# A change to a kernel

A Trainium2 kernel in raw Bass. Each change is traced through the code before it is run; then its result is given, and at the end why.

## The inputs

From the reference program:

~~~python
kernel_name = 'mk_gnn_preln_d4_gnn_r8_6a350a'
~~~

The reference program's inputs, by name, type and shape:

~~~text
x: float32 [6250, 128]
src: int32 [100000]
dst: int32 [100000]
L0_gnn_W1: float32 [3, 128, 128]
L0_gnn_b1: float32 [3, 128]
L0_gnn_W2: float32 [3, 128, 128]
L0_gnn_b2: float32 [3, 128]
L0_gnn_g: float32 [3, 2, 128]
L0_gnn_be: float32 [3, 2, 128]
L0_gnn_rm: float32 [3, 2, 128]
L0_gnn_rv: float32 [3, 2, 128]
L1_gnn_W_msg: float32 [128, 128]
L1_gnn_b_msg: float32 [128]
L1_gnn_W_att: float32 [256, 1]
L1_gnn_b_att: float32 [1]
L1_gnn_W_ih: float32 [384, 128]
L1_gnn_b_ih: float32 [384]
L1_gnn_W_hh: float32 [384, 128]
L1_gnn_b_hh: float32 [384]
L1_gnn_gamma: float32 [128]
L1_gnn_beta: float32 [128]
L2_gnn_enc_w1: float32 [128, 128]
L2_gnn_enc_b1: float32 [128]
L2_gnn_enc_w2: float32 [128, 128]
L2_gnn_enc_b2: float32 [128]
L2_gnn_conv_w: float32 [5, 128, 128]
L2_gnn_gru_wih: float32 [384, 128]
L2_gnn_gru_whh: float32 [384, 128]
L2_gnn_gru_bih: float32 [384]
L2_gnn_gru_bhh: float32 [384]
L2_gnn_dec_w1: float32 [128, 128]
L2_gnn_dec_b1: float32 [128]
L2_gnn_dec_w2: float32 [128, 128]
L2_gnn_dec_b2: float32 [128]
L3_gnn_W: float32 [128, 128]
L3_gnn_b: float32 [128]
~~~

## The kernel

This version passes the check below. Parts that the changes do not touch are left out, as marked.

~~~python
from collections import defaultdict
from contextlib import ExitStack, contextmanager
from dataclasses import dataclass
import numpy as np
import concourse.bass as bass
from concourse import mybir
F32 = mybir.dt.float32
BF16 = mybir.dt.bfloat16
U8 = mybir.dt.uint8
U16 = mybir.dt.uint16
I16 = mybir.dt.int16
F16 = mybir.dt.float16
# ... lines 13 to 20 left out
P = 128
NB = -(-N // P)
# ... lines 23 to 28 left out
SLOTS = 7
# ... lines 30 to 33 left out
PAIR = 2 * P
NCHUNK = (NB + 1) // 2
# ... lines 36 to 44 left out
MOST_BANKS = 7
FULL_P, FULL_K = divmod(N, NB)
THIRDS = [(0, 19), (19, 16), (35, 14)]
# ... lines 48 to 58 left out
TAKE_AT = 1
# ... lines 60 to 95 left out
RUN = 8
# ... lines 97 to 132 left out
        self.engine, self.sem, self.n = engine, sem, 0
# ... lines 134 to 143 left out
    def stage(self, source, target, bit, c0=0, c1=FREE):
# ... lines 145 to 147 left out
    def turn(self, source, target, bit, c0=0, c1=FREE, falls=True):
# ... lines 149 to 158 left out
def sort_edges(nc, net, src, dst, hot, loads, seen, factors):
    ps = net.ps
# ... lines 161 to 168 left out
    with ExitStack() as tmp, stage(nc, *names) as (block, s):
# ... lines 170 to 190 left out
        c0 = BG * WINDOW
# ... lines 192 to 194 left out
        twice_mean, apart, both, var = (moments[:, n, :] for n in range(4))
# ... lines 196 to 199 left out
        def _(e):
# ... lines 201 to 317 left out
            e.tensor_tensor(apart, half_means[0], half_means[1], ALU.subtract).then_inc(ch.sem, ch.up())
            e.tensor_tensor(both, half_sums[0], half_sums[1], ALU.add).then_inc(ch.sem, ch.up()); e.wait_ge(ch.sem, ch.n)
            e.scalar_tensor_tensor(apart, apart, 0.25, apart, ALU.mult, ALU.mult).then_inc(ch.sem, ch.up()); e.wait_ge(ch.sem, ch.n)
            e.scalar_tensor_tensor(var, both, 1.0 / P, apart, ALU.mult, ALU.add).then_inc(ch.sem, ch.up())
# ... lines 322 to 454 left out
def fill_counts(nc, net, count, hot, seen, stored, many):
    ps = net.ps
# ... lines 457 to 464 left out
    c0 = THIRD_PAIRS[EARLY][0] * PAIR
# ... lines 466 to 469 left out
    with ExitStack() as tmp, stage(nc, *names, held=stored) as (block, s):
        left = [scratch(nc, tmp, f"left{u}", [P, P, NCHUNK], BF16) for u in (0, 1)]
        apart = scratch(nc, tmp, "apart", [P, P // RUN, NCHUNK * RUN], I16)
# ... lines 473 to 493 left out
        def _(e):
            for k in range(NB + EARLY_LAG):
                u = k % 2
                if k < NB:
# ... lines 498 to 502 left out
                    e.tensor_tensor(apart[:, :, :], marks_by[:, :, :], of_block(codes_by, k % CODE_SLOTS, RUN), ALU.bitwise_xor).then_inc(s["apart"], 1)
                    e.tensor_tensor(left[u][:, :, :], orders_by[:, :, :], of_block(row_of, k, 1), ALU.is_equal).then_inc(s["left"], 1)
                    e.wait_ge(s["apart"], k + 1)
                    e.tensor_scalar(flat(right[u]), apart[:, :, :], 256.0, 256.0, ALU.min, ALU.subtract).then_inc(s["right"], 1)
# ... lines 507 to 536 left out
        def _(e):
            for k in range(NB + EARLY_LAG):
                u, j = k % 2, k - EARLY_LAG
                for g in range(groups):
                    bank = g % 2 * 2
# ... lines 542 to 573 left out
        def _(e):
            def spread(k):
                b0, b1, o = k * NCHUNK, (k + 1) * NCHUNK, k % CODE_SLOTS * codes_each
                if k >= CODE_SLOTS:
                    e.wait_ge(s["apart"], k - CODE_SLOTS + 1)
# ... lines 579 to 587 left out
            for k in range(NB):
# ... lines 589 to 595 left out
                for g in range(groups):
                    t0, t1 = PER * g, min(PER * g + PER, NCHUNK)
                    bank = g % 2 * 2
# ... lines 599 to 630 left out
def count_anything(nc, net, src, dst, count, more):
    ps = net.ps
# ... lines 633 to 635 left out
    with ExitStack() as ctx:
# ... lines 637 to 655 left out
        with ExitStack() as tmp, stage(nc, "pad", "edges", "ord", "zeros", "dve", "keys", "tr", "kout") as (block, s):
# ... lines 657 to 693 left out
            def _(e):
# ... lines 695 to 700 left out
                for weight, order in ((weights[0], order_i[:, 0:6, :]), (weights[1], order_i[:, 6:GROUP, :])):
                    e.tensor_scalar(weight, order, 0.0, float(FIRST_MARK), ALU.is_gt, ALU.mult).then_inc(ch.sem, ch.up())
                e.tensor_scalar(dump[:, :], dump_i[:, :], KEY_BASE, None, ALU.bitwise_or).then_inc(ch.sem, ch.up())
                e.wait_ge(ch.sem, ch.n)
                for weight in weights:
                    e.tensor_scalar(weight, weight, 1.0, None, ALU.add).then_inc(ch.sem, ch.up())
# ... lines 707 to 835 left out
class Net:
# ... lines 837 to 847 left out
        self.ps = ctx.enter_context(nc.psum_tensor("ps", [P, 8, 512], F32))
# ... lines 849 to 875 left out
        nc, ps = self.nc, self.ps
# ... lines 877 to 977 left out
    def messages(self, msg, w, bias, column_bias, column_out):
        nc, ps = self.nc, self.ps
        with ExitStack() as tmp, stage(nc, "passed", "dve", *pairs("cut"), credited=pairs("made", "taken")) as (block, s):
# ... lines 981 to 992 left out
            def _(e):
                with e.Fori(0, NSLAB) as i:
                    for u, (_, nb) in enumerate(PARTS):
                        e.wait_ge(s[f"cut{u}"], i + 1)
                        e.sem_inc(s["passed"])
                        e.wait_ge(s[f"taken{u}"], i + 1)
# ... lines 999 to 1005 left out
            def _(e):
                ch = Count(e, s["dve"])
                with e.Fori(0, NSLAB) as i:
                    for u, (b0, nb) in enumerate(PARTS):
# ... lines 1010 to 1020 left out
                        e.sem_inc(s[f"taken{u}"])
# ... lines 1022 to 1044 left out
    def sum_over(self, plane, w=None, add_self=False, load=(), prepare_act=None, prepare_dve=None):
        nc, ps = self.nc, self.ps
        turns = NB // SLOTS
        first = plane == 0
# ... lines 1049 to 1054 left out
        with ExitStack() as tmp, stage(nc, *names, credited=credited) as (block, s):
# ... lines 1056 to 1131 left out
            def _(e):
                def product(i, u):
# ... lines 1134 to 1141 left out
                    for b in range(PARTS[u][1]):
                        o = ps[:, SPARE, b * P:(b + 1) * P]
                        piece = part[u][:, b * P:(b + 1) * P]
# ... lines 1145 to 1177 left out
            def take(e, half, chunks):
                for g, (_, c0, n) in enumerate(WIDENERS[half]):
                    e.wait_ge(s[f"used{g}"], half * NB + NB + 1)
                    e.sem_inc(s["passed"])
                    for c in range(c0, c0 + n):
                        if c in chunks:
# ... lines 1184 to 1188 left out
                            elif add_self:
# ... lines 1190 to 1193 left out
            alone = add_self or not first
            shares = ([], range(MOST_BANKS)) if alone else (range(1, MOST_BANKS, 2), range(0, MOST_BANKS, 2))
            @block.scalar
            def _(e):
# ... lines 1198 to 1209 left out
                if first:
# ... lines 1211 to 1219 left out
            def _(e):
                def turn(t, kk, next_slab, half):
                    for j in range(SLOTS):
                        if first and isinstance(t, int) or next_slab:
# ... lines 1224 to 1237 left out
    def dense(self, source, layers, target, first_relu=False):
        nc, ps = self.nc, self.ps
        L = len(layers)
        credited = pairs(*[f"mm{n}_" for n in range(L)], *[f"act{n}_" for n in range(1, L + 1)])
        with stage(nc, "passed", "act", *pairs("act0_"), credited=credited) as (block, s):
# ... lines 1243 to 1246 left out
            def _(e):
                with e.Fori(0, NCH // 2) as i:
                    for n, (w, _, _, _) in enumerate(layers):
# ... lines 1250 to 1258 left out
            def _(e):
                ch = Count(e, s["act"])
                with e.Fori(0, NCH // 2) as i:
# ... lines 1262 to 1268 left out
                    for n, (_, func, scale, bias) in enumerate(layers):
# ... lines 1270 to 1283 left out
        nc, ps = self.nc, self.ps
# ... lines 1285 to 1351 left out
        nc, ps = self.nc, self.ps
# ... lines 1353 to 1370 left out
    def attend(self, msg, scores, source_scores, gate_room, plane=0):
        nc, ps = self.nc, self.ps
        turns = NB // SLOTS
        names = ["passed", f"used_cut{SLOTS - 1}"] + [f"{n}{j}" for n in ("cut", "slot") for j in range(SLOTS)]\
            + [f"{n}{c}" for n in ("gate", "weighed") for c in range(MOST_BANKS)]
        credited = [f"free{j}" for j in range(SLOTS)] + [f"used_cut{j}" for j in range(SLOTS - 1)]\
            + [f"{n}{c}" for n in ("out", "used") for c in range(MOST_BANKS)]
        with ExitStack() as tmp, stage(nc, *names, credited=credited) as (block, s):
            gate = gate_room
            piece = scratch(nc, tmp, "piece", [P, SLOTS, P])
# ... lines 1381 to 1385 left out
            def _(e):
                e.memset(gate[:, 0:P], 0.0).then_inc(cleared, 1)
                with e.Fori(0, 2) as half:
                    with e.Fori(0, turns) as kk:
                        for j in range(SLOTS):
                            e.wait_ge(s[f"used_cut{j}"], half * turns + kk + 1)
                            e.sem_inc(s["passed"])
                            e.tensor_copy(piece[:, j, :], msg[:, bass.ds(kk * (SLOTS * P) + j * P, P)])\
# ... lines 1394 to 1409 left out
            def _(e):
                for half in (0, 1):
                    last = len(MM_CHUNKS[half]) - 1
                    with e.Fori(0, turns) as kk:
                        for j in range(SLOTS):
# ... lines 1415 to 1417 left out
                            for c, (w0, size) in enumerate(MM_CHUNKS[half]):
                                w0, w1 = w0 // PAIR * PAIR, w0 + size
# ... lines 1420 to 1437 left out
            def _(e):
                for half in (0, 1):
# ... lines 1440 to 1444 left out
                    if half:
                        e.wait_ge(s[f"used{MOST_BANKS - 1}"], NB + 1)
                    with e.Fori(0, turns) as kk:
                        for j in range(SLOTS):
# ... lines 1449 to 1451 left out
                            for c, (w0, size) in enumerate(MM_CHUNKS[half]):
                                e.wait_ge(s[f"weighed{c}"], n + 1)
                                e.sem_inc(s["passed"])
                                ins = e.matmul(ps[:, c, 0:size], piece[:, j, :], gate[:, w0:w0 + size], start=False, stop=True,
# ... lines 1456 to 1461 left out
    def batch_norm(self, gamma, beta):
# ... lines 1463 to 1467 left out
        with ExitStack() as tmp, stage(nc, "passed", "dve", "stats", "root", "inv", "done") as (block, s):
# ... lines 1469 to 1489 left out
            def _(e):
# ... lines 1491 to 1493 left out
                with e.Fori(0, NSLAB) as i:
                    e.activation(self.hT[:, bass.ds(i * SLAB, SLAB)], self.hT[:, bass.ds(i * SLAB, SLAB)], ACT.Identity,
                                 scale=scale[:, 0:1], bias=shift[:, 0:1]).then_inc(s["done"], 1)
                e.wait_ge(s["done"], NSLAB)
    def finish(self, out):
        nc, ps = self.nc, self.ps
# ... lines 1500 to 1549 left out
class Decode:
    first: tuple
# ... lines 1552 to 1571 left out
class Leave:
    first: tuple
# ... lines 1574 to 1586 left out
class Out:
    weight: object
    out: object
@dataclass(frozen=True)
class Chunk:
    first: int
    blocks: int
    layer: int
    third: int
    at: int
    turn: int
    lane: int
    apart: int
# ... lines 1600 to 1604 left out
    def cols(self):
        return slice(self.first * P, (self.first + self.blocks) * P)
# ... lines 1607 to 1609 left out
class Flow:
    def __init__(self, net, layers, add_self=False, enter=None, given=()):
        self.net, self.layers, self.add_self, self.enter, self.given = net, layers, add_self, enter, given
        self.row_slots = ROW_SLOTS if enter is None else STEP_ROW_SLOTS
        self.gated = isinstance(layers[0], Gru)
        self.kinds = ["dense" if isinstance(l, list) else "leave" if isinstance(l, Leave) else "attend" if isinstance(l, Attend) else "out" if isinstance(l, Out) else "decode" if l.after else "gru"
                      for l in layers]
        self.parts = [(n, q) for n, kind in enumerate(self.kinds) for q in (ATTEND_PARTS if kind == "attend" else range(3))
                      if n or q not in given]
        self.total = len(self.parts) * NB
        self.plain = sum(self.kinds[n] != "attend" for n, _ in self.parts) * NB
        self.head, self.chunks = [], []
        self.need = [[0] * NB for _ in layers]
# ... lines 1623 to 1629 left out
        for third, (n, q) in [(-1, (0, q)) for q in given] + [*enumerate(self.parts)]:
            base, tail = (third + 1) * NB, third + 1 == len(self.parts)
            moves = n + 1 < len(layers) and self.kinds[n] in ("dense", "gru")
            for j, (b, nb) in enumerate(self.chunk_blocks(q)):
                spaced = 2 if tail else LEAVE_EVERY[q] if self.kinds[n] == "leave" else EVERY
                at = base + (TAKE_AT + 1 if tail else 1) + spaced * j
                made += n + 1 < len(layers) and not moves
                moved += moves
                late = 1 + sum(c.layer == n for c in self.chunks)
                turn = late if self.kinds[n] == "attend" else len(self.chunks) + 1
                self.chunks.append(Chunk(b, nb, n, third, at, turn, j % 2 if tail else 0, int(tail and j > 0),
# ... lines 1641 to 1648 left out
        for c in self.head + self.chunks:
            if c.layer + 1 < len(layers):
                if c.layer < 0:
                    self.turning[c.product].append(c)
                    self.products = c.made
                for b in range(c.first, c.first + c.blocks):
                    if c.moved:
                        self.shuffled[c.layer + 1, b] = c
# ... lines 1657 to 1662 stand in the diff
        return sum(c.at < g for c in self.chunks if self.kinds[c.layer] == "leave")
    def blocks_upto(self, c):
        return sum(d.blocks for d in self.chunks if d.layer == c.layer and d.late <= c.late)
    def entering_at(self, g):
        return [self.entering[g]] if g in self.entering else []
    def step(self, c):
        return self.layers[c.layer].gru if self.kinds[c.layer] == "attend" else self.layers[c.layer]
    def steps_of(self, kind):
        return [c for c in self.chunks if self.kinds[c.layer] == kind]
    def gated_due(self, g):
        return [c for c in self.starting[g] if self.kinds[c.layer] in ("gru", "decode", "attend")]
    def part_of(self, third):
        return self.parts[third][1]
    def weighed_upto(self, g, c):
        first = self.plain // NB
        return sum(NB * len(SUMS[self.part_of(t)]) for t in range(first, g // NB)) + g % NB * len(SUMS[self.part_of(g // NB)]) + c + 1
    @staticmethod
    def chunk_blocks(q):
        b0, n = THIRDS[q]
# ... lines 1682 to 1684 left out
    def takes(self, third):
        n = len(SUMS[self.part_of(third)])
        return (range(n), range(0)) if self.add_self and self.kinds[self.parts[third][0]] != "attend" else (range(0, n, 2), range(1, n, 2))
    def taken(self, third, upto):
        done = [sum(len(self.takes(t)[i]) for t in range(third)) for i in (0, 1)]
        return [done[i] + sum(c < upto for c in self.takes(third)[i]) for i in (0, 1)]
    def run(self):
        net, nc, ps = self.net, self.net.nc, self.net.ps
        total, plain, gated, layers = self.total, self.plain, self.gated, self.layers
        L = 0 if gated else len(layers[0])
        final = layers[-1].out if self.kinds[-1] == "out" else None
# ... lines 1696 to 1699 left out
        dense = sum(self.kinds[c.layer] == "dense" for c in self.chunks)
        last_third = len(self.parts)
        SOURCE = 7
        names = [f"row{j}" for j in range(row_slots)] + [
            "high", "hi", "lo", "wide_act", "wide_dve", "used", "summed", "took_dve", "took_act", "product", "kept",
            "first", "second", "mid", "gates", "rz", "pre", "new", "next", "dve", "gated", "gate", "weighed", "attended",
            "hidden", "relu", "decoded", "biased", "opened", "spread", "pool", "scaled", "biases", "last", "done", "store",
            "measured", "power", "factors", "normal", "turned", "added", "seen", "rooted", "even", "back", "plain",
            "coded", "code", "encoded", "entered", "squares", "moved0", "moved1", "w_turned", "w_cut", "w_made", "w_kept", *[f"lv_{n}" for n in LEAVE if leaving]]
        with ExitStack() as tmp, stage(nc, *names) as (block, s):
# ... lines 1710 to 1713 left out
            room = [[scratch(nc, tmp, f"room{i}{u}", [P, PAIR]) for u in (0, 1)] for i in range(3 if gated or leaving else 1)]
            if final is not None:
                mid = [scratch(nc, tmp, f"mid{u}", [P, PAIR]) for u in (0, 1)]
            squares = mid if final is not None else [scratch(nc, tmp, f"squares{u}", [P, PAIR]) for u in (0, 1)]
            bn = self.enter.bn if self.enter is not None else layers[-1].bn if attends else None
# ... lines 1719 to 1738 left out
            def piece(layer, k, dt=F32):
# ... lines 1740 to 1742 left out
                whole = source(layer, c.first, c.blocks).bitcast(dt)
                return whole.rearrange("p (i k b) -> p i k b", i=SQUARES, b=SQUARE)[:, :, k - c.first, :]
            def like(tile, layer, k):
                return tile.rearrange("p (i b) -> p i b", b=SQUARE) if (layer, k) in self.shuffled else tile
            def sums_at(q, c):
                w0, size = SUMS[q][c]
                o = THIRDS[q][0] * P + w0 - (P if q == 0 else 0)
                return slice(o, o + size)
            def weights(g, c, whole=False):
                w0, size = SUMS[self.part_of(g // NB)][c]
                c0 = (self.weighed_upto(g, c) - 1) % GATE_SLOTS * 512
                lead = w0 % PAIR
# ... lines 1755 to 1764 left out
            def store(e, q, turn=0, turns=1):
# ... lines 1766 to 1768 left out
                for i, group in enumerate(groups):
# ... lines 1770 to 1773 left out
                    e.wait_ge(s["done"], at)
# ... lines 1775 to 1782 left out
            def _(e):
                for g in range(total):
                    n, q, k = self.where(g)
                    if g >= row_slots:
                        if g - row_slots < plain:
# ... lines 1788 to 1792 left out
                    e.dma_start(rows[:, g % row_slots, 0:nt * PAIR], net.count[k * P:(k + 1) * P, t0 * PAIR:(t0 + nt) * PAIR])\
                        .then_inc(s[f"row{g % row_slots}"], 16)
                    for c in self.moving[g - row_slots]:
# ... lines 1796 to 1798 left out
                        kept = source(c.layer + 1, c.first, c.blocks).rearrange("p (i x) -> p i x", i=SQUARES)
# ... lines 1800 to 1802 left out
                    if final is not None and n + 1 == len(layers) and k == STORE_AT and q == 2:
                        store(e, 0)
                e.wait_ge(s["wide_act"], plain)
                e.wait_ge(s["wide_dve"], plain)
# ... lines 1807 to 1812 left out
            def _(e):
# ... lines 1814 to 1820 left out
                for g in self.steps:
# ... lines 1822 to 1845 left out
                    if not 0 <= g < plain:
# ... lines 1847 to 1858 left out
                    for c in self.due(g - CHAIN["bias"], "decode"):
                        e.wait_ge(s["kept"], c.made)
                        x = net.xN[:, c.cols].rearrange("p (b f) -> p b f", f=P)
                        e.tensor_tensor(x, x, along(layers[c.layer].after.next_bias, c.blocks), ALU.add).then_inc(s["biases"], 1)
            @block.tensor
            def _(e):
# ... lines 1865 to 1868 left out
                for g in self.steps:
# ... lines 1870 to 1874 left out
                    if 0 <= g < total:
                        n, q, k = self.where(g)
                        weighing = g >= plain
# ... lines 1878 to 1884 left out
                        for c, (w0, size) in enumerate(SUMS[q]):
# ... lines 1886 to 1895 left out
                            if k == 0 and g:
                                dve, act = self.taken(g // NB - 1, c + 1)
# ... lines 1898 to 1912 left out
                    for c in self.entering_at(g - ENTER["turned"]):
# ... lines 1914 to 1916 left out
                        if c.made > 3:
                            e.wait_ge(s["plain"], c.made - 3)
# ... lines 1919 to 1921 left out
                    for c in self.entering_at(g - ENTER["back"]):
                        e.wait_ge(s["even"], c.made)
                        if c.made > 1:
                            e.wait_ge(s["plain"], c.made - 1)
                        e.wait_ge(s["added"], min(c.made + 2, len(self.head)))
                        for b in range(c.blocks):
                            ins = e.transpose(ps[:, 5, PAIR + b * P:PAIR + (b + 1) * P], room[1][c.made % 2][:, b * P:(b + 1) * P],
                                              net.ident[:, :])
                        ins.then_inc(s["back"], 1)
                    for c in self.entering_at(g - ENTER["coded"]):
                        e.wait_ge(s["plain"], c.made)
# ... lines 1933 to 1938 left out
                    for c in self.entering_at(g - ENTER["encoded"]):
# ... lines 1940 to 1942 left out
                        e.matmul(ps[:, 6, PAIR:PAIR + c.size], self.enter.dense[1][0], mid[c.made % 2][:, 0:c.size], start=True, stop=True)\
                            .then_inc(s["encoded"], 1)
                    for c in self.due(g - LEAVE["first"], "leave"):
                        dve, _ = self.taken(c.third, MOST_BANKS)
# ... lines 1947 to 1952 left out
                        e.matmul(ps[:, 4, 0:c.size], layers[c.layer].first[0], net.aggT[:, c.cols], start=True, stop=True)\
                            .then_inc(s["lv_first"], 1)
                    for c in self.due(g - LEAVE["second"], "leave"):
# ... lines 1956 to 1960 left out
                        for b in range(c.blocks):
                            ins = e.matmul(ps[:, 5, b * P:(b + 1) * P], room[0][c.late % 2][:, b * P:(b + 1) * P],
                                           layers[c.layer].second[0], start=True, stop=True)
# ... lines 1964 to 1973 left out
                    for c in self.due(g - LEAVE["message"], "leave"):
# ... lines 1975 to 1977 left out
                        for b in range(c.blocks):
                            ins = e.matmul(ps[:, 7, b * (D + 1):(b + 1) * (D + 1)], net.hT[:, (c.first + b) * P:(c.first + b + 1) * P],
                                           layers[c.layer].message[0], start=True, stop=True)
                        ins.then_inc(s["lv_message"], 1)
                    for c in self.due(g - LEAVE["score"], "leave"):
                        e.wait_ge(s["lv_state"], c.late)
                        e.wait_ge(s["lv_relu"], self.leaves_before(g + 1))
                        if c.late > 1:
                            e.wait_ge(s["lv_scored"], c.late - 1)
                        e.matmul(ps[:, 4, 0:c.size], layers[c.layer].target, net.hT[:, c.cols], start=True, stop=True)\
                            .then_inc(s["lv_score"], 1)
# ... lines 1989 to 2008 stand in the diff
                            if self.enter is not None and c.turn == 1:
                                e.wait_ge(s["w_kept"], self.enter.steps)
                            if attends and c.turn == 1:
                                e.wait_ge(s["lv_shift"], len(leaves))
                                e.wait_ge(s["lv_state"], len(leaves))
                            if c.turn > 1 + c.apart:
                                e.wait_ge(s["rz"], 2 * (c.turn - 1 - c.apart))
                                e.wait_ge(s["pre"], c.turn - 1 - c.apart)
                            for g_ in (0, 1):
                                o = ps[:, bank, g_ * PAIR:g_ * PAIR + c.size]
                                e.matmul(o, gates_of(c)[g_], net.aggT[:, c.cols], start=True, stop=False)
                                e.matmul(o, gru.w_state[g_], net.hT[:, c.cols], start=False, stop=True)
                            e.matmul(ps[:, bank + 1, PAIR:PAIR + c.size], gru.w_state[2], net.hT[:, c.cols], start=True, stop=True)
                            e.matmul(ps[:, bank + 1, 0:c.size], gates_of(c)[2], net.aggT[:, c.cols], start=True, stop=True)\
                                .then_inc(s["gates"], 1)
                        else:
                            if c.turn > 1 + c.apart:
                                e.wait_ge(s["mid" if L > 1 else "next"], c.turn - 1 - c.apart)
                            e.matmul(ps[:, bank, 0:c.size], layers[c.layer][0][0], net.aggT[:, c.cols], start=True, stop=True)\
                                .then_inc(s["first"], 1)
                    for c in self.starting[g - 1] if L > 1 else ():
                        if self.kinds[c.layer] in ("leave", "attend"):
                            continue
                        e.wait_ge(s["mid"], c.turn)
                        if c.turn > 1 + c.apart:
                            e.wait_ge(s["next"], c.turn - 1 - c.apart)
                        e.matmul(ps[:, 1 if c.lane else 6, 0:c.size], layers[c.layer][1][0], room[0][c.turn % 2][:, 0:c.size],
                                 start=True, stop=True).then_inc(s["second"], 1)
                    for c in self.due(g - CHAIN["hidden"], "decode"):
# ... lines 2038 to 2041 left out
                        e.matmul(ps[:, SOURCE, 0:c.size], layers[c.layer].after.first[0], net.hT[:, c.cols], start=True, stop=True)\
                            .then_inc(s["hidden"], 1)
                    for c in self.due(g - CHAIN["decoded"], "decode"):
                        e.wait_ge(s["relu"], c.late)
                        for b in range(c.blocks):
                            ins = e.matmul(ps[:, SOURCE, PAIR + b * P:PAIR + (b + 1) * P], mid[c.late % 2][:, b * P:(b + 1) * P],
                                           layers[c.layer].after.second[0], start=True, stop=True)
                        ins.then_inc(s["decoded"], 1)
                    for c in self.turning[g]:
# ... lines 2051 to 2053 left out
                        for b in range(c.blocks):
                            o = ps[:, SOURCE, b * P:(b + 1) * P]
                            piece = net.hT[:, (c.first + b) * P:(c.first + b + 1) * P]
                            ins = e.transpose(o, piece, net.ident[:, :])
                        ins.then_inc(s["product"], 1)
            def take(e, third, mine, name):
                q = self.part_of(third)
                before = sum(len(SUMS[self.part_of(t)]) - 1 for t in range(third))
                for c in mine:
                    if self.kinds[self.parts[third][0]] == "attend":
                        e.wait_ge(s["attended"], self.weighed_upto((third + 1) * NB - 1, c))
                    elif c + 1 < len(SUMS[q]):
                        e.wait_ge(s["summed"], before + c + 1)
                    else:
                        e.wait_ge(s["used"], (third + 1) * NB)
                    o, size = sums_at(q, c), SUMS[q][c][1]
                    if self.add_self and self.kinds[self.parts[third][0]] != "attend":
                        ins = e.tensor_tensor(net.aggT[:, o], ps[:, c, 0:size], net.hT[:, o], ALU.add)
                    elif name == "took_act":
# ... lines 2073 to 2077 left out
            def _(e):
# ... lines 2079 to 2083 left out
                for g in self.steps:
# ... lines 2085 to 2087 left out
                    if plain <= g < total:
                        n, q, k = self.where(g)
                        e.wait_ge(s["lv_sent"], self.need[n][k])
                        if g == plain:
                            e.wait_ge(s["high"], plain)
                            e.wait_ge(s["lo"], plain)
                        if k == 0:
                            e.wait_ge(s["lv_scored"], max(d.late for d in leaves if self.part_of(d.third) == q))
                        for c, (w0, size) in enumerate(SUMS[q]):
                            piece = self.weighed_upto(g, c)
                            if piece > GATE_SLOTS:
                                e.wait_ge(s["attended"], piece - GATE_SLOTS)
                            e.activation(weights(g, c), layers[n].target_scores[:, sums_at(q, c)], ACT.Sigmoid,
                                         bias=layers[n].source_scores[:, k:k + 1]).then_inc(s["gate"], 1)
                    if 0 <= g < plain:
                        n, q, k = self.where(g)
                        e.wait_ge(s["high"], g + 1)
                        if g >= CUT_SLOTS:
                            e.wait_ge(s["used"], g - CUT_SLOTS + 1)
                        e.copy(hi[:, g % CUT_SLOTS, :], high[:, g % CUT_SLOTS, :].bitcast(F32)).then_inc(s["hi"], 1)
                        e.wait_ge(s[f"row{g % row_slots}"], g // row_slots * 16 + 16)
# ... lines 2109 to 2115 stand in the diff
                        bank, u = 0 if c.lane else 5, c.turn % 2
                        if c.layer >= 0 and self.kinds[c.layer] in ("out", "leave"):
                            continue
                        if c in self.gated_due(behind):
                            e.wait_ge(s["gates"], c.turn)
                            if c.turn > 2:
                                e.wait_ge(s[passed], c.turn - 2)
                            elif attends:
                                e.wait_ge(s["lv_second"], len(leaves))
                                e.wait_ge(s["lv_seen"], NB)
                            for i in (0, 1):
                                e.activation(room[i][u][:, 0:c.size], ps[:, bank, i * PAIR:i * PAIR + c.size], ACT.Sigmoid,
                                             bias=self.step(c).b_sum[i]).then_inc(s["rz"], 1)
                        else:
                            _, func, scale, bias = layers[c.layer][0]
                            e.wait_ge(s["first"], c.turn)
# ... lines 2132 to 2134 left out
                            e.activation(out, ps[:, bank, 0:c.size], func, scale=scale, bias=bias)\
                                .then_inc(s["mid" if L > 1 else "next"], 1)
                    for c in self.starting[behind - 1]:
                        u = c.turn % 2
                        if c.layer >= 0 and self.kinds[c.layer] in ("out", "leave"):
# ... lines 2140 to 2144 left out
                        elif L > 1:
                            _, func, scale, bias = layers[c.layer][1]
                            e.wait_ge(s["second"], c.turn)
                            e.activation(net.hT[:, c.cols], ps[:, 1 if c.lane else 6, 0:c.size], func, scale=scale, bias=bias)\
# ... lines 2149 to 2155 left out
                    for c in self.entering_at(g - ENTER["plain"]):
# ... lines 2157 to 2159 left out
                        e.activation(room[2][c.made % 2][:, 0:c.size], ps[:, 5, PAIR:PAIR + c.size], ACT.Relu).then_inc(s["plain"], 1)
# ... lines 2161 to 2166 left out
                    for c in self.entering_at(g - ENTER["entered"]):
                        _, func, _, bias = self.enter.dense[1]
                        e.wait_ge(s["encoded"], c.made)
                        e.activation(net.hT[:, c.cols], ps[:, 6, PAIR:PAIR + c.size], func, bias=bias).then_inc(s["entered"], 1)
                    for c in self.due(g - LEAVE["relu"], "leave"):
                        _, func, scale, bias = layers[c.layer].first
# ... lines 2173 to 2179 left out
                    for c in self.due(g - LEAVE["even"], "leave"):
# ... lines 2181 to 2184 left out
                        for b in range(c.blocks):
                            ins = e.activation(room[2][u][:, b * P:(b + 1) * P], net.xN[:, (c.first + b) * P:(c.first + b + 1) * P],
# ... lines 2187 to 2191 left out
                    for c in self.due(g - LEAVE["scored"], "leave"):
                        e.wait_ge(s["lv_score"], c.late)
                        e.copy(layers[c.layer].target_scores[:, c.cols], ps[:, 4, 0:c.size]).then_inc(s["lv_scored"], 1)
                    for c in self.due(g - CHAIN["relu"], "decode"):
# ... lines 2196 to 2198 left out
                        e.activation(mid[c.late % 2][:, 0:c.size], ps[:, SOURCE, 0:c.size], ACT.Relu,
                                     bias=layers[c.layer].after.first[1]).then_inc(s["relu"], 1)
# ... lines 2201 to 2203 left out
                    for c in self.due(g - CHAIN["kept"], "decode"):
                        u = c.late % 2
                        e.wait_ge(s["scaled"], c.late)
                        for b in range(c.blocks):
                            ins = e.activation(source(c.layer + 1, c.first + b), net.xN[:, (c.first + b) * P:(c.first + b + 1) * P],
# ... lines 2209 to 2212 left out
                elif final is None:
# ... lines 2214 to 2218 left out
            def _(e):
                ch = Count(e, s["dve"])
                for g in self.steps:
                    if plain <= g < total:
                        n, q, k = self.where(g)
                        e.wait_ge(s[f"row{g % row_slots}"], g // row_slots * 16 + 16)
                        for c, (w0, size) in enumerate(SUMS[q]):
                            c0, c1 = w0 // PAIR * PAIR, w0 + size
# ... lines 2227 to 2230 left out
                    if 0 <= g < plain:
# ... lines 2232 to 2235 left out
                        elif q == 0 and self.need[n][k]:
                            e.wait_ge(s["kept"], self.need[n][k])
                        if g >= CUT_SLOTS:
                            e.wait_ge(s["hi"], g - CUT_SLOTS + 1)
                        e.tensor_scalar(like(high[:, g % CUT_SLOTS, :], n, k), piece(n, k, I32), HIGH_BITS, None, ALU.bitwise_and)\
                            .then_inc(s["high"], 1)
                        e.wait_ge(s[f"row{g % row_slots}"], g // row_slots * 16 + 16)
                        if g >= WIDE_SLOTS:
                            e.wait_ge(s["used"], g - WIDE_SLOTS + 1)
                        widen(e.tensor_copy, g, BY_ACT[q], THIRD_PAIRS[q][1] * PAIR).then_inc(s["wide_dve"], 1)
# ... lines 2246 to 2252 stand in the diff
                            bank, u = 0 if c.lane else 5, c.turn % 2
                            r, pre = room[0][u][:, 0:c.size], room[2][u][:, 0:c.size]
                            e.wait_ge(s["rz"], 2 * c.turn)
                            if attends and c.turn <= 2:
                                e.wait_ge(s["lv_turned"], len(leaves))
                            e.scalar_tensor_tensor(pre, ps[:, bank + 1, PAIR:PAIR + c.size], self.step(c).b_state[2], r,
                                                   ALU.add, ALU.mult).then_inc(ch.sem, ch.up())
                            e.wait_ge(ch.sem, ch.n)
                            e.tensor_tensor(pre, ps[:, bank + 1, 0:c.size], pre, ALU.add).then_inc(s["pre"], 1)
                        for c in self.gated_due(g - WIDE_SLOTS - 2):
# ... lines 2263 to 2267 left out
                            if self.kinds[c.layer] == "attend":
                                e.tensor_tensor(h, h, new, ALU.add).then_inc(s[passed], 1)
                                e.wait_ge(s[passed], c.turn)
                                for b in range(c.first, c.first + c.blocks):
# ... lines 2272 to 2276 left out
                            elif self.kinds[c.layer] == "gru":
# ... lines 2278 to 2288 left out
                    for c in self.entering_at(g - ENTER["even"]):
# ... lines 2290 to 2293 left out
                        for b in range(c.blocks):
                            ins = e.tensor_scalar(room[1][u][:, b * P:(b + 1) * P], net.xN[:, (c.first + b) * P:(c.first + b + 1) * P],
                                                  mv[u][:, b, 0:1], inv[u][:, b:b + 1], ALU.subtract, ALU.mult)
                        ins.then_inc(s["even"], 1)
                    for c in self.entering_at(g - ENTER["added"]):
# ... lines 2299 to 2302 left out
                        for b in range(c.blocks):
                            e.bn_stats(stats[u][:, b, :], net.xN[:, (c.first + b) * P:(c.first + b + 1) * P]).then_inc(ch.sem, ch.up())
# ... lines 2305 to 2307 left out
                    for c in self.turning[g - WIDE_SLOTS] if self.enter is not None else ():
                        if c.layer < 0:
                            e.wait_ge(s["product"], c.made)
                            e.tensor_copy(source(0, c.first, c.blocks), ps[:, SOURCE, 0:c.size]).then_inc(s["kept"], 1)
                    for c in self.due(g - CHAIN["biased"], "decode"):
                        e.wait_ge(s["decoded"], c.late)
                        e.tensor_tensor(mid[c.late % 2][:, 0:c.size].rearrange("p (b f) -> p b f", f=P),
                                        ps[:, SOURCE, PAIR:PAIR + c.size].rearrange("p (b f) -> p b f", f=P),
                                        along(layers[c.layer].after.second[1], c.blocks), ALU.add).then_inc(s["biased"], 1)
                    for c in self.due(g - CHAIN["scaled"], "decode"):
# ... lines 2318 to 2321 left out
                        e.tensor_tensor(net.xN[:, c.cols], net.xN[:, c.cols], mid[u][:, 0:c.size], ALU.add).then_inc(ch.sem, ch.up())
                        e.wait_ge(ch.sem, ch.n)
                        for b in range(c.blocks):
                            e.bn_stats(stats[u][:, b, :], net.xN[:, (c.first + b) * P:(c.first + b + 1) * P]).then_inc(ch.sem, ch.up())
                        e.wait_ge(ch.sem, ch.n)
                        for b in range(c.blocks):
                            e.bn_aggr(mv[u][:, b, :], stats[u][:, b, :]).then_inc(s["spread"], 1)
                    for c in self.due(g - WIDE_SLOTS, "out"):
# ... lines 2330 to 2336 stand in the diff
                        e.tensor_tensor(room[1][u][:, 0:c.size].rearrange("p (b f) -> p b f", f=P),
                                        ps[:, 5, 0:c.size].rearrange("p (b f) -> p b f", f=P),
                                        along(layers[c.layer].second[1], c.blocks), ALU.add).then_inc(s["lv_shift"], 1)
                        e.wait_ge(s["lv_shift"], c.late)
                        e.scalar_tensor_tensor(net.xN[:, c.cols], room[1][u][:, 0:c.size], 0.0, net.xN[:, c.cols], ALU.max, ALU.add)\
                            .then_inc(ch.sem, ch.up())
                        e.wait_ge(ch.sem, ch.n)
                        for b in range(c.blocks):
                            e.bn_stats(stats[u][:, b, :], net.xN[:, (c.first + b) * P:(c.first + b + 1) * P]).then_inc(ch.sem, ch.up())
# ... lines 2346 to 2350 left out
                    for c in self.due(g - LEAVE["sent"], "leave"):
                        made = ps[:, 7, 0:c.blocks * (D + 1)].rearrange("p (b f) -> p b f", f=D + 1)
                        _, row, column = layers[c.layer].message
                        e.wait_ge(s["lv_message"], c.late)
                        e.tensor_scalar(layers[c.layer].source_scores[:, c.first:c.first + c.blocks].rearrange("p (b a) -> p b a", a=1),
                                        made[:, :, D:D + 1], column, None, ALU.add).then_inc(ch.sem, ch.up())
                        e.tensor_tensor(layers[c.layer].messages[:, c.cols].rearrange("p (b f) -> p b f", f=P), made[:, :, 0:D],
# ... lines 2358 to 2362 left out
                if final is not None:
                    e.wait_ge(s["done"], self.chunks[-1].late)
def program(nc, a, out):
    count = nc.dram_tensor("count", [NP, ROW], U8, kind="Internal").ap()
    more = nc.dram_tensor("more", [(PLANES - 1) * NP, ROW], U8, kind="Internal").ap()
    with ExitStack() as ctx:
# ... lines 2369 to 2428 left out
        def factor_work(ch, n):
# ... lines 2430 to 2434 left out
            elif n == 1:
                e.tensor_tensor(t, scale, scale, ALU.mult).then_inc(ch.sem, ch.up())
                e.tensor_tensor(b1s[:, :], b1i[:, :], b1h[:, :], ALU.add).then_inc(ch.sem, ch.up())
            elif n == 2:
                e.scalar_tensor_tensor(t, var, LN_EPS, t, ALU.add, ALU.mult).then_inc(ch.sem, ch.up())
                e.tensor_tensor(b2s[:, :], b2i[:, :], b2h[:, :], ALU.add).then_inc(ch.sem, ch.up())
            elif n == 3:
                e.tensor_scalar(t, t, -0.5, 1.5, ALU.mult, ALU.add).then_inc(ch.sem, ch.up())
            elif n == 4:
                e.tensor_tensor(scale, scale, t, ALU.mult).then_inc(ch.sem, ch.up())
            elif n == 5:
                e.tensor_tensor(scale, scale, gain, ALU.mult).then_inc(ch.sem, ch.up())
            elif n == 6:
                e.tensor_tensor(shift, shift, mean, ALU.subtract).then_inc(ch.sem, ch.up())
            elif n == 7:
                e.tensor_tensor(fifth, fifth, scale, ALU.mult).then_inc(ch.sem, ch.up())
            elif n == 8:
                e.tensor_tensor(shift, shift, scale, ALU.mult).then_inc(ch.sem, ch.up())
            elif n == 9:
                e.tensor_tensor(last_shift[:, :], shift, last, ALU.add).then_inc(ch.sem, ch.up())
            elif n == 10:
                e.reciprocal(bn[:, 1, :], bn[:, 0, :]).then_inc(ch.sem, ch.up()); e.wait_ge(ch.sem, ch.n)
                e.tensor_tensor(bn[:, 2, :], bn[:, 1, :], bn[:, 1, :], ALU.mult).then_inc(ch.sem, ch.up())
            elif n == 11:
                e.scalar_tensor_tensor(bn[:, 2, :], fourth, LN_EPS, bn[:, 2, :], ALU.add, ALU.mult).then_inc(ch.sem, ch.up()); e.wait_ge(ch.sem, ch.n)
                e.tensor_scalar(bn[:, 2, :], bn[:, 2, :], -0.5, 1.5, ALU.mult, ALU.add).then_inc(ch.sem, ch.up())
            elif n == 12:
                e.tensor_tensor(bn[:, 1, :], bn[:, 1, :], bn[:, 2, :], ALU.mult).then_inc(ch.sem, ch.up())
                e.tensor_tensor(bn[:, 3, :], vec[:, 0, :], vec[:, 3, :], ALU.subtract).then_inc(ch.sem, ch.up())
            elif n == 13:
# ... lines 2465 to 2546 left out
~~~

## The check

Each version is built for the chip and then run in the instruction-level simulator with its race detector on. The run must end, and the outputs must be finite and agree with the reference within bounds. A version can fail by a data race, a semaphore race, a deadlock, NaN or inf, wrong values, a read of memory that it has not written, or a refusal by the build. The simulator fills memory that was never written with NaN and refuses most reads of bytes that still belong to an earlier tile. The race detector takes semaphore waits and drains, with what follows from them, as order. Queue order serves between TensorE's matmuls and transposes, except in the row-tile case below; on another engine it does not order a compute instruction's write after an earlier compute instruction's read, whatever the distance. It also counts as data races, when nothing orders them, two engines on one PSUM bank and 32-partition quadrant, reads included; two matmuls from different row tiles of one tiling mode into one bank and quadrant; and two Pool instructions in which different Q7 cores both read or both write the same 16 partitions, the cores being counted from each operand's start partition. A wait on an engine's compute instruction covers its earlier compute instructions. Most reads of SBUF or PSUM bytes last written under another tensor's name are refused, padding included.

## Change 1, to the kernel above

~~~diff
--- before.py
+++ after.py
@@ -1657,6 +1657,12 @@
                     self.need[c.layer + 1][b] = c.late if c.layer >= 0 and self.kinds[c.layer] == "leave" else c.made
         self.entering = {c.at: c for c in self.head} if enter is not None else {}
         self.steps = range(-ahead - 2 * (enter is not None), self.chunks[-1].at + LAG + WIDE_SLOTS + 1)
+    def take_at(self, g):
+        return 0 if g // NB * NB == self.plain else TAKE_AT
+    @staticmethod
+    def last_room(c):
+        j = (c.first - THIRDS[2][0]) // 2
+        return 4 + j // 2, j % 2 * PAIR
     def due(self, g, kind):
         return [c for c in self.starting[g] if c.layer >= 0 and self.kinds[c.layer] == kind]
     def leaves_before(self, g):
@@ -1989,20 +1995,24 @@
                     for c in self.starting[g]:
                         if c.layer >= 0 and self.kinds[c.layer] == "leave":
                             continue
+                        ending = self.kinds[c.layer] == "out" and c.third + 1 == last_third
                         if c.third >= 0:
-                            dve, act = self.taken(c.third, MOST_BANKS)
+                            dve, act = self.taken(c.third, (c.first - THIRDS[2][0]) // 4 + 1 if ending else MOST_BANKS)
                             e.wait_ge(s["took_dve"], dve)
                             if act:
                                 e.wait_ge(s["took_act"], act)
                         bank = 0 if c.lane else 5
                         if c.layer >= 0 and self.kinds[c.layer] == "out":
-                            if c.late > 1 + c.apart:
-                                e.wait_ge(s["done"], c.late - 1 - c.apart)
-                            else:
+                            if not ending and c.late > 1:
+                                e.wait_ge(s["done"], c.late - 1)
+                            elif ending and not c.apart:
+                                e.wait_ge(s["done"], c.late - 1)
+                            elif not ending:
                                 e.wait_ge(s["rz"], 2 * (c.turn - 1))
+                            bank, c0 = self.last_room(c) if ending else (bank, 0)
                             for b in range(c.blocks):
                                 piece = net.aggT[:, (c.first + b) * P:(c.first + b + 1) * P]
-                                ins = e.matmul(ps[:, bank, b * P:(b + 1) * P], piece, layers[c.layer].weight, start=True, stop=True)
+                                ins = e.matmul(ps[:, bank, c0 + b * P:c0 + (b + 1) * P], piece, layers[c.layer].weight, start=True, stop=True)
                             ins.then_inc(s["last"], 1)
                         elif c in self.gated_due(g):
                             gru = self.step(c)
@@ -2109,7 +2119,7 @@
                         if g >= WIDE_SLOTS:
                             e.wait_ge(s["used"], g - WIDE_SLOTS + 1)
                         widen(e.copy, g, 0, BY_ACT[q]).then_inc(s["wide_act"], 1)
-                    if g >= NB and g % NB == TAKE_AT and g // NB <= last_third:
+                    if g >= NB and g % NB == self.take_at(g) and g // NB <= last_third:
                         take(e, g // NB - 1, self.takes(g // NB - 1)[1], "took_act")
                     behind = g - WIDE_SLOTS
                     for c in self.starting[behind]:
@@ -2246,7 +2256,7 @@
                         e.wait_ge(s["high"], g + 1)
                         e.tensor_tensor(like(lo[:, g % CUT_SLOTS, :], n, k), piece(n, k), like(high[:, g % CUT_SLOTS, :].bitcast(F32), n, k),
                                         ALU.subtract).then_inc(s["lo"], 1)
-                    if g >= NB and g % NB == TAKE_AT and g // NB <= last_third:
+                    if g >= NB and g % NB == self.take_at(g) and g // NB <= last_third:
                         take(e, g // NB - 1, self.takes(g // NB - 1)[0], "took_dve")
                     if gated or attends:
                         for c in self.gated_due(g - WIDE_SLOTS):
@@ -2330,7 +2340,8 @@
                         x = net.xN[:, c.cols]
                         e.wait_ge(s["last"], c.late)
                         e.wait_ge(s["biases"], c.late)
-                        e.tensor_tensor(x, ps[:, 0 if c.lane else 5, 0:c.size], x, ALU.add).then_inc(s["done"], 1)
+                        bank, c0 = self.last_room(c) if c.third + 1 == last_third else (5, 0)
+                        e.tensor_tensor(x, ps[:, bank, c0:c0 + c.size], x, ALU.add).then_inc(s["done"], 1)
                     for c in self.due(g - LEAVE["shift"], "leave"):
                         u = c.late % 2
                         e.wait_ge(s["lv_second"], c.late)
~~~

### Trace

**Step 1. The hunks.**
- Hunk 1 adds `take_at(g)`, which gives 0 in the third that starts at `self.plain` and `TAKE_AT` = 1 elsewhere. It also adds `last_room(c)`, which gives a PSUM bank `4 + j // 2` and a column `j % 2 * PAIR`, with PAIR = 256.
- Hunk 2 (TensorE) adds `ending`. It lowers the `took_dve`/`took_act` thresholds for ending chunks, rewrites the waits on `done` and `rz`, and sends ending products to banks 4 to 7.
- Hunk 3 (ScalarE) and hunk 4 (VectorE) move the step of `take` to `take_at(g)`.
- Hunk 5 (VectorE) reads the ending product from the new bank and column, and increments `done`.

**Step 2. Indices of `last_room`.** `THIRDS[2]` is (35, 14), so the third covers blocks 35 to 48. With two blocks per chunk the firsts are 35, 37, ..., 47 and j runs 0 to 6. The splitting code of `chunk_blocks` is left out. The division by 2 and the `PAIR` widths agree with two blocks.
- j=0: bank 4, column 0.
- j=1: bank 4, column 256.
- j=2: bank 5, column 0.
- j=3: bank 5, column 256.
- j=6: bank 7, column 0.

Each product is 256 fp32 wide and ends at column 512 at most, so every matmul stays inside one 2 KiB bank. No access is out of bounds. VectorE takes one PSUM input and one SBUF input, `x`, which is legal.

**Step 3. Thresholds of `took`.** Does a product read sums that have not been taken? `(c.first - 35) // 4 + 1` gives 1, 1, 2, 2, 3, 3, 4 for j = 0 to 6. A 512-column sum piece holds four blocks, so blocks 35 to 38 are in piece 0 and 47 to 48 are in piece 3, if `SUMS[2]` is cut at 512. `taken` counts the members of `takes` below the limit, in the order in which `take` goes through them. For j=2 without `add_self` this gives one VectorE piece (0) and one ScalarE piece (1), which are the pieces it reads. The aggT reads are covered by `e.wait_ge(s["took_dve"], dve)` and its ScalarE twin.

**Step 4. Sums against products.** TensorE may now write a product while VectorE still takes a later piece. The third's own sums fill four pieces, banks 0 to 3, and the products use 4 to 7. The sets do not meet, so a take of bank 3 does not collide with a product in bank 4.

**Step 5. The moved take.** Without an attend layer `plain` equals `total`, so the final take runs at step `total` instead of `total + 1`. It waits for `summed` and, for the last piece, `used` at `(third + 1) * NB`. TensorE issues those sums by its step `total - 1`. VectorE issues its high, wide and lo work for `total - 1` before its step `total`, as the printed loop shows. For a cycle, TensorE before the end of step `total - 1` would have to need something VectorE or ScalarE issues after that take. A chunk that starts late enough could do so through `pre` or `next`, but the values of `EVERY` and `WIDE_SLOTS` are left out. No cycle is visible in the printed lines.

**Step 6. First trip of the ending waits, j=0.** `apart` is `int(tail and j > 0)`, so it is 0 here. The branch `elif ending and not c.apart` waits for `done` at `late - 1`, which covers every earlier out chunk. Since a wait on a VectorE instruction covers its earlier ones, the earlier VectorE reads of banks 4, 5 and 6 are behind it. Non-ending chunks have `apart` 0; with `late` above 1 they wait for `late - 1`, and the first goes to the `rz` line, as before.

**Step 7. Second trip, j=1.** Here `apart` = 1 and `ending` is true. The first branch needs `not ending`, the second needs `not c.apart`, and the third needs `not ending`. No branch is entered, so no wait on `done` remains. The removed line had waited for `done` at `late - 2`, and lanes alternated between banks 0 and 5, so the writer and the reader of consecutive chunks were in different banks.

The `took` thresholds of j=1 are those of j=0 (limit 1), already met. TensorE therefore goes from the j=0 matmuls, which increment `last` to L, to the j=1 matmuls in `ps[:, 4, 256:512]` without a wait that can hold it.

**Step 8. The reader of j=0.** VectorE runs `e.wait_ge(s["last"], c.late)` with L, then `e.tensor_tensor(x, ps[:, bank, c0:c0 + c.size], x, ALU.add)` on bank 4, columns 0 to 255. Does anything place this read after the j=1 matmuls, or those after it? `last` ≥ L is met by j=0 alone; j=1 raises it to L + 1, which this read does not await. `biases` comes from the Pool engine's addition on xN. Its printed form waits for `kept` under "decode", and nothing printed there concerns the j=1 product. In the other direction TensorE waits for no `done`. The two are unordered.

Do disjoint columns help? The Trainium skill's PSUM page says that different engines accessing one bank and 32-partition quadrant collide even at disjoint columns, and must be guarded by bank and quadrant. Both operands span all 128 partitions, so all four quadrants are shared.

**Step 9. Middle and last trips.** j=2 and j=3 repeat this in bank 5, and j=4 and j=5 in bank 6. j=3 has the limit 2 that j=2 already met. j=6 is alone in bank 7, so only its predecessors are exposed. The step distance `WIDE_SLOTS` between matmul and add is program placement only and gives no order between the two engines.

**Step 10. Values.** Each matmul has `start=True`, which clears written-bits over the whole bank but leaves data. j=1 clears bits of j=0 whose single-matmul group is complete, so nothing is lost in accumulation. Wrong sums are not expected from the flags.

**Step 11. Weighing.** Sums, indices and bank bounds close. The moved take leaves a small deadlock doubt that rests on unseen constants. The pairing of two chunks in one bank, with the `done` wait gone for `apart` chunks, leaves TensorE's write of j=1 and VectorE's read of j=0 in bank 4 without any order. The forecast is that the race detector reports this PSUM bank conflict first.

Verdict before the run: it fails with a data race (chance of passing: 10 in 100).

### Result

The version failed with a data race.

~~~text
PsumBankConflict: PSUM bank conflict (core 0): DVE READ(ps) and the earlier PE WRITE(ps) both use PSUM bank 4, partitions 0-31, and nothing orders them: the earlier instruction is PE instruction #15084 and engine DVE is only synchronized with PE instructions through #15082.
Prior Instruction I-42594 :  PE Matmult out=[dt.float32@ps_set+2432:[[4096, 128], [1, 128]]] in=[dt.float32@wT_set+2048:[[2176, 128], [1, 128]], dt.float32@aggT_set+4864:[[6272, 128], [1, 128]]] start_tensor_calc=True stop_tensor_calc=True tile_size=(128, 128) tile_position=(0, 0)  update:S[last_25193]++1
Current Instruction I-58030 : DVE TensorTensor wait:S[biases_25192]>=19 out=[dt.float32@xN_set+4480:[[6272, 128], [1, 256]]] in=[dt.float32@ps_set+2048:[[4096, 128], [1, 256]], dt.float32@xN_set+4480:[[6272, 128], [1, 256]]] op=AluOpType.add  update:S[done_25194]++1
~~~

## Trying a fix

Steps 7 to 9 found it. PE #15084 is j=1's second matmul (bank 4, column 384, aggT block 38); the DVE add reads j=0 at ps+2048 and knows PE only through #15082. Seven chunks need seven banks: 4 to 7, then 0 to 2, already taken.

~~~diff
--- before.py
+++ after.py
@@ -1663,5 +1663,5 @@
     def last_room(c):
         j = (c.first - THIRDS[2][0]) // 2
-        return 4 + j // 2, j % 2 * PAIR
+        return (4 + j) % 8, 0
     def due(self, g, kind):
         return [c for c in self.starting[g] if c.layer >= 0 and self.kinds[c.layer] == kind]
~~~

Each ending product gets a bank of its own, and its reader follows through last_room. The new risk is banks 0 to 2: j=4 to 6 wait for piece limits 3, 3 and 4, so the takes of pieces 0 to 2 are done, likely from banks 0 to 2. Piece 3 stays in bank 3. Bank 7 was already used by j=6 under the same waits as j=3. Left-out readers of PSUM remain a small doubt. Chance of passing: 88 in 100.

The patched version passed the check.

The passing run confirms that one bank per product, with no `done` wait restored, clears the conflict; it was not run on a chip. The patch cures the fault, adds no order and gives up only the packing. "Need seven banks" is too strong: two banks with `done` waits passed before. "Same waits as j=3" is false: j=6's limit is 4, j=3's 2. Banks 0 to 2 rest on the left-out `SUMS`.

## Why change 1 failed

The deciding rule, in the check and on the Trainium skill's PSUM page, is one bank and quadrant, even at disjoint columns. The kernel before the change alternated banks 5 and 0 in the last third and waited there, from j=1 on, for `done` at `late - 2`. In the packed layout that wait alone would not have been enough, since it does not cover the read of the chunk just before.

A run on a chip could go wrong: where the accesses meet, the PSUM page gives an error and mostly wrong reads. Whether they meet on a chip was not tried.

The trace in hindsight. The forecast was right; steps 7 and 8 decided it.

Step 3 is false in "one VectorE piece (0) and one ScalarE piece (1), which are the pieces it reads": by the step's own 512 cut, j=2 reads blocks 39 and 40, both in piece 1 only. The limit 2 still covers that.

Steps 2, 3 and 4 rest on the left-out `chunk_blocks` and `SUMS`. Step 5 left a deadlock doubt; the patched version keeps `take_at`, so its run settles that in the simulator.

To carry over. When a change packs several products into a PSUM bank or drops a wait on their reader, compare each write with every access that another engine makes to the same bank and quadrant, whatever the columns, and look for what orders the two.
